# A change to a kernel

A Trainium2 kernel in raw Bass. Each change is traced through the code before it is run; then its result is given, and at the end why.

## The inputs

From the reference program:

~~~python
kernel_name = 'mk_decoder_preln_d1_seqx_r4_104d21'
~~~

The reference program's inputs, by name, type and shape:

~~~text
x: float32 [8, 512, 256]
ctx_1024: float32 [8, 512, 256]
mask_BxSxS2_ik1: int32 [8, 512, 512]
L0_attn_ln_g: float32 [256]
L0_attn_ln_b: float32 [256]
L0_attn_w_qkvb: float32 [256, 1024]
L0_attn_b_qkvb: float32 [1024]
L0_attn_w_out: float32 [256, 256]
L0_attn_b_out: float32 [256]
L0_xattn_gamma: float32 [256]
L0_xattn_beta: float32 [256]
L0_ffn_ln_g: float32 [256]
L0_ffn_ln_b: float32 [256]
L0_ffn_w1: float32 [1024, 256]
L0_ffn_w2: float32 [256, 1024]
~~~

## The kernel

This version passes the check below. Parts that the changes do not touch are left out, as marked.

~~~python
import math
from contextlib import ExitStack
import numpy as np
import concourse.bass as bass
from concourse import mybir
F32 = mybir.dt.float32
BF16 = mybir.dt.bfloat16
I32 = mybir.dt.int32
ALU = mybir.AluOpType
ACT = mybir.ActivationFunctionType
AX = mybir.AxisListType
P = 128
B, S, D = 8, 512, 256
NH, HD = 16, 16
NW = S // P
NT = B * NW
DC = D // P
FF = 1024
FC = FF // P
CH = 8
NCH = P // CH
HE = HD + 1
SEG = 128
LN_EPS = 1e-5
NORM_EPS = 1e-6
NEG = -9000000000000000.0
ROUND = 12582912.0
BITS = 31
def quantile_ranks(n):
    at = np.float32(1.0 - 0.005) * np.float32(n - 1)
    low, high = np.floor(at), np.ceil(at)
    weight = np.float32(at - low)
    return n - int(low), n - int(high), float(np.float32(1) - weight), float(weight)
class Chain:
    def __init__(self, engine, sem):
        self.engine, self.sem, self.k = engine, sem, 0
    def issue(self, instruction):
        self.k += 1
        instruction.then_inc(self.sem, 1)
        return self.k
    def need(self, place):
        self.engine.wait_ge(self.sem, place)
    def __call__(self, instruction):
        self.need(self.issue(instruction))
    def restart(self):
        self.engine.sem_clear(self.sem)
        self.k = 0
def decoder(nc, x, ctx, mask, ln_g, ln_b, w_qkvb, b_qkvb, w_out, b_out, x_gamma, x_beta,
# ... lines 49 to 53 left out
    def row(v):
        return v.rearrange("(a n) -> a n", a=1)
    def column(v):
        return v.rearrange("(c p) -> p c", p=P)
    def everywhere(v):
        return v.rearrange("(a n) -> a n", a=1).broadcast_to([P, v.shape[0]])
    with ExitStack() as stack:
        def sb(name, shape, dt=F32):
            return stack.enter_context(nc.sbuf_tensor(name, shape, dt))
        def sem(name):
            return stack.enter_context(nc.semaphore(name))
        xs = sb("xs", [P, NT, D])
        ident = sb("ident", [P, P])
        ident_b = sb("ident_b", [P, P], BF16)
        ones = sb("ones", [P, P])
# ... lines 69 to 82 left out
        nT = [sb(f"nT{k}", [P, DC, P]) for k in range(2)]
        ARENA = NT * FF
        arena = sb("arena", [P, ARENA])
        at = [0]
        def take(n):
            at[0] += n
            assert at[0] <= ARENA
            return arena[:, at[0] - n:at[0]]
        projn = take(3 * B * D).rearrange("p (s b n) -> p s b n", s=3, b=B)
# ... lines 92 to 101 left out
        un = take(P * HD)
        att = take(NH * P)
        sq_tmp = uscaled
        wraw = [arena[:, k * 2 * FF:(k + 1) * 2 * FF].rearrange("p (c n) -> p c n", c=(FC, DC)[k]) for k in range(2)]
        at[0] = 0
# ... lines 107 to 118 left out
        at[0] = 0
        g = take(NT * FF).rearrange("p (n f) -> p n f", n=NT)
        y = arena[:, ARENA - NT * D:ARENA].rearrange("p (n d) -> p n d", n=NT)
        WORK = 7744
        work = sb("work", [P, WORK])
        def take_work(n):
            at[0] += n
            assert at[0] <= WORK, at[0]
            return work[:, at[0] - n:at[0]]
        at[0] = 0
        wq_s = take_work(DC * 4 * D).rearrange("p (c n) -> p c n", c=DC)
        wo_s = take_work(DC * D).rearrange("p (c n) -> p c n", c=DC)
        bias_s = take_work(4 * D)
        qT = take_work(DC * 2 * P).rearrange("p (h e t) -> p h e t", h=DC, e=2)
        kT = take_work(DC * P).rearrange("p (h t) -> p h t", h=DC)
        kst = take_work(D)
        sblk = take_work(B * DC * P).rearrange("p (b h n) -> p b h n", b=B, h=DC)
        sraw = take_work(D)
        same_head = take_work(P)
        on = take_work(D)
        kk_c = [take_work(CH) for _ in range(2)]
        err = [take_work(HD) for _ in range(2)]
        dif = [take_work(HD) for _ in range(2)]
        probe, pool_probe = (take_work(1)[0:1, :] for _ in range(2))
        oT = take_work(D).rearrange("p (c n) -> p c n", c=DC)
# ... lines 144 to 147 left out
        at[0] = 0
# ... lines 149 to 152 left out
        hqT = [take_work(FF // 2).bitcast(BF16) for _ in range(2)]
        junk = take_work(NT * FF // SEG * 2).bitcast(mybir.dt.uint8)
        m8 = [take_work(8 * FC) for _ in range(2)]
        v_i = sb("v_i", [P, 1], I32)
        c_i = sb("c_i", [P, 1], I32)
        bit_i = sb("bit_i", [P, 1], I32)
        keep_i = sb("keep_i", [P, 1], I32)
        cnt = sb("cnt", [P, 1])
        acc = sb("acc", [P, 1])
        acc2 = sb("acc2", [P, 2])
        row2b = sb("row2b", [1, 2])
        flag2 = sb("flag2", [P, 2], I32)
        top2 = sb("top2", [P, 2])
        row2 = sb("row2", [1, 2])
        lowv = sb("lowv", [P, 1])
        amax = sb("amax", [P, 1])
        sq_s = sb("sq_s", [P, 2])
        deq = sb("deq", [P, 2])
        flag = sb("flag", [P, 2], I32)
        ps = [stack.enter_context(nc.psum_tensor(f"ps{k}", [P, 512], F32)) for k in range(4)]
        psT = [stack.enter_context(nc.psum_tensor(f"psT{k}", [P, 512], F32)) for k in range(2)]
        psX = stack.enter_context(nc.psum_tensor("psX", [P, 512], F32))
        psY = stack.enter_context(nc.psum_tensor("psY", [P, 512], F32))
        psO = [psX[:, 0:D], psY[:, 0:D]]
        turn_ps, sw_ps, qk_ps, o_ps = psT[0], psT[1], psY, psX
# ... lines 178 to 182 left out
         upd_out, up_ready, un_T, un_out, kn_copied) = [sem(n) for n in (
             "biases_ready xn_ready xn_T nT_ready nT_used proj_out head_T heads_out knorm_done staged chunk_done "
             "upd_out up_ready un_T un_out kn_copied").split()]
        (qk_out, kst_ready, s_mm, s_out, s_masked, s_added, att_mm, att_out, att_masked, o_mm, on_ready, on_T,
         oT_ready, xr_ready, w_mm, x_out) = [sem(n) for n in (
             "qk_out kst_ready s_mm s_out s_masked s_added att_mm att_out att_masked o_mm on_ready on_T "
             "oT_ready xr_ready w_mm x_out").split()]
        ctx_in = [sem(f"ctx_in{k}") for k in range(2)]
        (b_done, ctx_T, ctxT_ready, q_ready, q_T, qT_ready, logit_mm, logit_ready, prob_ready,
# ... lines 192 to 203 left out
        scale_ready = [sem(f"scale_ready{k}") for k in range(2)]
        C = 2
        block = stack.enter_context(nc.Block())
        def settle(engine, n=7):
            engine.wait_ge(consts, n)
        def flat(ap):
            return ap.rearrange("p a n -> p (a n)")
        @block.sync
        def _(sp):
            for w in range(NW):
                sp.dma_start(xs[:, w * B:(w + 1) * B, :], x_v[:, w]).then_inc(x_in, 16)
            sp.dma_start(wq_s, w_qkvb.rearrange("(c p) n -> p c n", p=P)).then_inc(w_in, 16)
            sp.dma_start(wo_s, w_out.rearrange("(c p) n -> p c n", p=P)).then_inc(w_in, 16)
            sp.dma_start(bias_s[0:1, 0:3 * D], row(b_qkvb)[:, D:4 * D]).then_inc(w_in, 16)
            sp.dma_start(bias_s[0:1, 3 * D:4 * D], row(b_out)).then_inc(w_in, 16)
            for c in range(DC):
                sp.dma_start(lng_s[:, c:c + 1], ln_g[c * P:(c + 1) * P].rearrange("(p a) -> p a", a=1)).then_inc(w_in, 16)
                sp.dma_start(lnb_s[:, c:c + 1], ln_b[c * P:(c + 1) * P].rearrange("(p a) -> p a", a=1)).then_inc(w_in, 16)
                sp.dma_start(qb_s[:, c:c + 1], b_qkvb[c * P:(c + 1) * P].rearrange("(p a) -> p a", a=1)).then_inc(w_in, 16)
                sp.dma_start(kb_s[:, c:c + 1], b_qkvb[D + c * P:D + (c + 1) * P].rearrange("(p a) -> p a", a=1)).then_inc(w_in, 16)
            sp.dma_start(wraw[0], w1.rearrange("(c p) n -> p c n", p=P)).then_inc(wraw_in, 16)
            sp.dma_start(wraw[1], w2.rearrange("(c p) n -> p c n", p=P)).then_inc(wraw_in, 16)
            sp.wait_ge(x_out, NT + C)
            for t, vec in ((xg_s, x_gamma), (xb_s, x_beta), (fg_s, f_g), (fb_s, f_b)):
                sp.dma_start(t[:, :], everywhere(vec)).then_inc(const_in, 16)
            with sp.Fori(0, B // 2) as bp:
                for k in range(2):
                    b = bp * 2 + k
                    sp.wait_ge(b_done, b - 1 + C)
                    sp.dma_start(ctx_s[k], ctx_v[:, bass.ds(b, 1)].rearrange("p a k d -> p (a k) d")).then_inc(ctx_in[k], 16)
                    sp.dma_start(mask_s[k], mask_v[:, bass.ds(b, 1)].rearrange("p a w t -> p (a w) t")).then_inc(ctx_in[k], 16)
            with sp.Fori(0, NW) as w:
                with sp.Fori(0, B) as b:
                    sp.wait_ge(out_ready, w * B + b + 1 + C)
                    sp.dma_start(out_v[:, bass.ds(w, 1), bass.ds(b, 1)].rearrange("p a c d -> p (a c) d"),
                                 xs[:, bass.ds(w * B + b, 1), :]).then_inc(stored, 16)
            sp.wait_ge(stored, 16 * NT)
        @block.gpsimd
        def _(pool):
            nc.gpsimd.memset(ident[:, :], 0.0).then_inc(pool_own, 1)
            nc.gpsimd.memset(ones[:, :], 1.0).then_inc(consts, 1)
            nc.gpsimd.memset(nstate, 0.0).then_inc(consts, 1)
            nc.gpsimd.memset(upd_c[1], 0.0).then_inc(consts, 1)
            nc.gpsimd.memset(hk[:, (2 * P - 1) * HD:], 0.0).then_inc(consts, 1)
            nc.gpsimd.memset(sblk.rearrange("p b h n -> p (b h n)"), 0.0).then_inc(consts, 1)
            nc.gpsimd.memset(same_head, 1.0).then_inc(pool_own, 1)
            pool.wait_ge(pool_own, 2)
            blocks = same_head.rearrange("p (h i) -> p h i", h=NH // DC)
            nc.gpsimd.affine_select(out=blocks, in_=blocks, compare_op=ALU.is_ge, fill=0.0, base=0,
                                    pattern=[[-HD, NH // DC], [0, HD]], channel_multiplier=1).then_inc(pool_own, 1)
            pool.wait_ge(pool_own, 3)
            nc.gpsimd.affine_select(out=blocks, in_=blocks, compare_op=ALU.is_ge, fill=0.0, base=HD - 1,
                                    pattern=[[HD, NH // DC], [0, HD]], channel_multiplier=-1).then_inc(pool_own, 1)
            nc.gpsimd.affine_select(out=ident[:, :], in_=ident[:, :], compare_op=ALU.not_equal, fill=1.0,
                                    base=0, pattern=[[-1, P]], channel_multiplier=1).then_inc(consts, 1)
            pool.wait_ge(consts, 6)
            nc.gpsimd.tensor_copy(ident_b[:, :], ident[:, :]).then_inc(consts, 1)
            pool.wait_ge(pool_own, 4)
            G = nc.gpsimd
            for s in (staged, upd_out, s_added):
# ... lines 264 to 266 left out
            def stage(p, c):
                G.tensor_copy(key_c[p], hk[:, bass.ds(c * (CH * HD), CH * HD)])
                G.tensor_copy(beta_c[p], hb[:, bass.ds(c * (CH * HD), CH * HD)])
                G.tensor_copy(kk_c[p], hg[:, bass.ds(c * CH, CH)])
                own(G.tensor_copy(prods[p][:, :, :, HD:HE].rearrange("p t i j -> p (t i j)"),
                                  hv[:, bass.ds(c * (CH * HD), CH * HD)]))
                pool.sem_inc(staged, 1)
            def after_chunk(w, cp, p, more):
                g = w * NCH + cp * 2 + p
                pool.wait_ge(chunk_done, g + 1)
                own(G.tensor_copy(hv[:, bass.ds((g % (2 * NCH)) * (CH * HD), CH * HD)], upd_c[p]))
                pool.sem_inc(upd_out, 1)
                if more:
                    stage(p, (g + 2) % (2 * NCH))
            def tile_masks(o):
                pool.wait_ge(att_out, 4 * o + 8)
                own(G.tensor_copy(pool_probe, same_head[0:1, 0:1]))
                heads = att.rearrange("p (h t) -> p h t", h=NH)
                G.affine_select(out=heads, in_=heads, compare_op=ALU.is_ge, fill=0.0, base=0,
                                pattern=[[0, NH], [1, P]], channel_multiplier=-1).then_inc(att_masked, 1)
                pool.wait_ge(s_out, o + 1)
                both = sraw.rearrange("p (h n) -> p h n", h=DC)
                own(G.tensor_tensor(both, both, same_head.rearrange("p (a n) -> p a n", a=1).broadcast_to([P, DC, P]),
                                    ALU.mult))
                b = bass.ds(o % B, 1)
                old = sblk[:, b].rearrange("p a h n -> p (a h) n")
                G.tensor_tensor(old, old, both, ALU.add).then_inc(s_added, 1)
            def window_done(w):
                pool.wait_ge(un_T, w * 4 + C)
                G.tensor_tensor(uscaled.rearrange("p (t i) -> p t i", i=HD), hv[:, bass.ds((w % 2) * (P * HD), P * HD)].rearrange("p (t i) -> p t i", i=HD),
                                hr[:, bass.ds((w % 2) * P, P)].rearrange("p (t i) -> p t i", i=1).broadcast_to([P, P, HD]),
                                ALU.mult).then_inc(up_ready, 1)
                pool.wait_ge(up_ready, w + 1)
            def window(w, masks, last):
                first = 0
# ... lines 302 to 328 left out
        def shared_lanes(q, par):
            kept = (hk, hv, hb)[q // 4][:, bass.ds(par * (P * HD), P * HD)]
            d = 4 * (q % 4)
            return kept.rearrange("p (t n) -> p t n", n=HD)[:, :, d:d + 4]
        @block.scalar
        def _(act):
            A = nc.scalar
            own = Chain(act, act_own)
            for s in (nT_ready, proj_out, qk_out, on_ready, x_out, qT_ready, prob_ready, probT_ready, hqT_ready,
                      gabs, gq_ready, gqT_ready):
                act.sem_inc(s, C)
            for q in range(8):
# ... lines 341 to 343 left out
                else:
                    dst = flat(w2t[:, 2 * (q - 4):2 * (q - 4) + 2, :])
                A.activation(dst, ps[q % 4][:, :], ACT.Copy).then_inc(tern_out, 1)
            def root(number, n):
                act.wait_ge(sqrt_in, number)
                A.activation(tmp[1][:, 0:n], tmp[0][:, 0:n], ACT.Sqrt).then_inc(roots, 1)
            root(1, NT)
            root(2, NT)
            act.wait_ge(w_in, 16 * 12)
            act.wait_ge(biases_ready, 1)
            act.sem_inc(att_out, 4)
            def norm_and_turn(i, q, k):
                act.wait_ge(xn_T, q - 1 + C)
                settle(act, 1)
                A.activation(xn[k][:, :], flat(xs[:, bass.ds(i, 1), :]), ACT.Identity,
                             bias=mean[:, bass.ds(i, 1)], scale=scale1[:, bass.ds(i, 1)]).then_inc(xn_ready, 1)
            def scaled_by_feature(q, k):
                act.wait_ge(xn_T, q + 1 + C)
                act.wait_ge(nT_used, q - 1 + C)
                for c in range(DC):
                    last = A.activation(nT[k][:, c, :], turn_ps[:, c * P:(c + 1) * P], ACT.Identity,
                                        bias=lnb_s[:, c:c + 1], scale=lng_s[:, c:c + 1])
                last.then_inc(nT_ready, 1)
            def project(w, q0):
                with act.Fori(0, B // 2) as bp:
                    for k in range(2):
                        i, q = w * B + bp * 2 + k, q0 + bp * 2 + k
                        norm_and_turn(i, q, k)
                        scaled_by_feature(q, k)
                        act.wait_ge(nT_used, q + 1 + C)
                        settle(act, 2)
                        b = bass.ds(bp * 2 + k, 1)
                        A.activation(projn[:, 0:2, b, :].rearrange("p s a n -> p s (a n)"),
                                     ps[2 * k][:, :].rearrange("p (s n) -> p s n", s=2), ACT.Copy)
                        A.activation(flat(projn[:, 2, b, :]), ps[2 * k + 1][:, 0:D], ACT.Sigmoid).then_inc(proj_out, 1)
            def heads(w):
                for q in range(12):
                    act.wait_ge(head_T, w * 12 + q + 1)
                    settle(act, 1 + q % 6)
                    A.activation(shared_lanes(q, w % 2), ps[q % 4][:, :].rearrange("p (d t) -> p t d", d=4),
                                 ACT.Copy).then_inc(heads_out, 1)
                act.wait_ge(sqrt_in, 2 + w + 1)
                A.activation(tmp[1][:, :], tmp[0][:, :], ACT.Sqrt).then_inc(roots, 1)
            def outputs(w, q0):
                for q in range(4):
                    act.wait_ge(un_T, w * 4 + q + 1 + C)
                    A.activation(un.rearrange("p (n d) -> p n d", d=HD)[:, :, 4 * q:4 * q + 4],
                                 ps[q][:, :].rearrange("p (d n) -> p n d", d=4), ACT.Copy).then_inc(un_out, 1)
                def queries_and_keys(o):
                    for hc in range(DC):
                        for e in range(2):
                            A.activation(qT[:, hc, e, :], qk_ps[:, hc * P:(hc + 1) * P], ACT.Identity,
                                         bias=qbias[:, hc, e:e + 1], scale=parity[:, e:e + 1])
                        last = A.activation(kT[:, hc, :], qk_ps[:, (DC + hc) * P:(DC + hc + 1) * P], ACT.Identity,
                                            bias=kb_s[:, hc:hc + 1])
                    last.then_inc(qk_out, 1)
                def tile(b, k, ahead=2):
                    o, q = w * B + b, q0 + b
                    for r in range(4):
                        act.wait_ge(att_mm, 4 * o + r + 1)
                        A.activation(att[:, r * 512:(r + 1) * 512], ps[r][:, :], ACT.Copy).then_inc(att_out, 1)
                    act.wait_ge(s_mm, o + C)
                    A.activation(kst, flat(kn[:, bass.ds(b, 1), :]), ACT.Copy).then_inc(kst_ready, 1)
                    if ahead > 0:
                        scaled_by_feature(q + 1, 1 - k)
                    A.activation(xn[k][:, :], flat(xs[:, bass.ds(o, 1), :]), ACT.Identity,
                                 bias=shift1[:, bass.ds(o, 1)], scale=rstd[:, bass.ds(o, 1)]).then_inc(xr_ready, 1)
                    if ahead > 0:
                        act.wait_ge(nT_used, q + 2 + C)
                        queries_and_keys(o + 1)
                    act.wait_ge(o_mm, o + 1)
                    A.activation(on, o_ps[:, 0:D], ACT.Copy).then_inc(on_ready, 1)
                    act.wait_ge(on_T, o + 1)
                    A.activation(flat(oT), turn_ps[:, 0:D], ACT.Copy).then_inc(oT_ready, 1)
                    if ahead > 1:
                        norm_and_turn(o + 2, q + 2, k)
                    act.wait_ge(s_mm, o + 1 + C)
                    act.wait_ge(s_added, o + C)
                    A.activation(sraw, o_ps[:, 0:D], ACT.Copy).then_inc(s_out, 1)
                    act.wait_ge(w_mm, o + 1)
                    own(A.activation(probe, sw_ps[0:1, 0:1], ACT.Copy))
                    A.activation(flat(xs[:, bass.ds(o, 1), :]), sw_ps[:, 0:D], ACT.Copy).then_inc(x_out, 1)
                norm_and_turn(w * B, q0, 0)
                scaled_by_feature(q0, 0)
                norm_and_turn(w * B + 1, q0 + 1, 1)
                act.wait_ge(nT_used, q0 + 1 + C)
                queries_and_keys(w * B)
                with act.Fori(0, B // 2 - 1) as bp:
                    own.restart()
                    for k in range(2):
                        tile(bp * 2 + k, k)
                own.restart()
                tile(B - 2, 0, ahead=1)
                tile(B - 1, 1, ahead=0)
            project(0, 0)
            heads(0)
            with act.Fori(1, NW) as w:
                own.restart()
                act.wait_ge(proj_out, w * B + C)
                settle(act, 1)
                own(A.activation(kn.rearrange("p b n -> p (b n)"), projn[:, 0].rearrange("p b n -> p (b n)"), ACT.Copy))
# ... lines 445 to 503 left out
        def _(v):
            V = nc.vector
# ... lines 506 to 508 left out
            def newton(dst, t, r, m, chain=own):
                chain(V.reciprocal(dst, r))
                chain(V.tensor_tensor(m, dst, dst, ALU.mult))
                chain(V.tensor_tensor(m, m, t, ALU.mult))
                chain(V.tensor_scalar(m, m, -0.5, 1.5, ALU.mult, ALU.add))
                chain(V.tensor_tensor(dst, dst, m, ALU.mult))
            T = [t[:, 0:NT] for t in tmp]
            def inv_sqrt(dst, var, number):
                V.tensor_scalar(T[0], var, LN_EPS, None, ALU.add).then_inc(sqrt_in, 1)
                v.wait_ge(roots, number)
                newton(dst, T[0], T[1], T[3])
            def tile_stats(src):
                with v.Fori(0, NT) as n:
                    own.restart()
                    own(V.bn_stats(flat(stats[:, bass.ds(n, 1), :]), flat(src[:, bass.ds(n, 1), :])))
                own.restart()
            def mean_var(mu, var, m):
                a, b = stats[:, :, 1], stats[:, :, 4]
                own(V.tensor_tensor(mu, a, b, ALU.add))
                own(V.tensor_scalar(mu, mu, 0.5, None, ALU.mult))
                own(V.tensor_tensor(m, a, b, ALU.subtract))
                own(V.tensor_tensor(m, m, m, ALU.mult))
                own(V.tensor_tensor(var, stats[:, :, 2], stats[:, :, 5], ALU.add))
                own(V.tensor_scalar(m, m, 0.25, None, ALU.mult))
                own(V.tensor_scalar(var, var, 1.0 / D, None, ALU.mult))
                own(V.tensor_tensor(var, var, m, ALU.add))
            def twice_normed(number):
                mean_var(mean[:, :], T[2], T[3])
                inv_sqrt(rstd[:, :], T[2], number)
                own(V.tensor_tensor(T[0], rstd[:, :], rstd[:, :], ALU.mult))
                own(V.tensor_tensor(T[2], T[0], T[2], ALU.mult))
                inv_sqrt(scale1[:, :], T[2], number + 1)
                own(V.tensor_tensor(scale1[:, :], scale1[:, :], rstd[:, :], ALU.mult))
            v.wait_ge(wraw_in, 32)
            for k in range(2):
                wr = wraw[k].rearrange("p c n -> p (c n)")
                own(V.tensor_reduce(wsum[:, k:k + 1], wr, AX.X, ALU.add, apply_absolute_value=True))
            v.wait_ge(consts, 7)
            V.tensor_copy(acc2[:, :], wsum[:, :]).then_inc(abs_ready, 1)
            v.wait_ge(abs_sum, 1)
            own(V.tensor_scalar(gam[:, :], psX[:, 0:2], 1.0 / (FF * D), 1e-5, ALU.mult, ALU.add))
# ... lines 550 to 561 left out
            own(V.tensor_tensor(mean[:, :], mean[:, :], scale1[:, :], ALU.mult))
            own(V.tensor_scalar(mean[:, :], mean[:, :], -1.0, None, ALU.mult))
            heads_of = ident[:, :].rearrange("p (h e d) -> p e h d", e=2, d=HD)
            v.wait_ge(w_in, 16 * 12)
            for e in range(2):
                own(V.tensor_reduce(parity[:, e:e + 1], heads_of[:, e], AX.XY, ALU.add))
                own(V.tensor_scalar(qbias[:, :, e], qb_s, parity[:, e:e + 1], None, ALU.mult))
            v.sem_inc(biases_ready, 1)
            def key_norms(w, wait_un=True):
                par = w % 2
                v.wait_ge(heads_out, 12 * (w + 1))
                if wait_un:
                    v.wait_ge(un_T, 4 * (w - 1) + C)
# ... lines 575 to 692 left out
            def candidates(ab, m, n, n_seg, chain):
                for s in range(n_seg - 1):
                    V.max(m[:, 8 * s:8 * s + 8], ab[:, s * SEG:(s + 1) * SEG])
                s = n_seg - 1
                chain(V.max(m[:, 8 * s:8 * s + 8], ab[:, s * SEG:(s + 1) * SEG]))
                chain(V.tensor_copy(cand[:, bass.ds(n * (8 * n_seg), 8 * n_seg)], m[:, 0:8 * n_seg]))
# ... lines 699 to 731 left out
            def across(part_s, whole_s, n, chain):
                V.tensor_copy(acc2[:, :], top2[:, :]).then_inc(part_s, 1)
                v.wait_ge(whole_s, n)
                chain(V.tensor_reduce(row2[:, :], psX[0:1, 0:2 * P].rearrange("p (a n) -> p a n", a=2), AX.X, ALU.max))
                V.tensor_copy(row2b[:, :], row2[:, :]).then_inc(part_s, 1)
                v.wait_ge(whole_s, n + 1)
            def low_value(chain):
                chain(V.tensor_copy(lowv[:, :], psX[:, 0:1]))
                chain(V.copy_predicated(lowv[:, :], keep_i[:, :], v_i[:, :].bitcast(F32)))
# ... lines 741 to 810 left out
            with v.Fori(0, NT // 2) as n2:
                own.restart()
                for k in range(2):
# ... lines 814 to 819 left out
                    xt = flat(xs[:, bass.ds(n, 1), :])
                    V.scalar_tensor_tensor(xt, psO[k], deq[:, 1:2], xt, ALU.mult, ALU.add).then_inc(out_ready, 1)
            own.restart()
        @block.tensor
        def _(pe):
            M = nc.tensor
            for s in (b_done, un_T, nT_used, s_mm, xn_T, q_T, logit_mm, prob_T, pv_ready, hq_T, up_mm, gq_T, down_mm):
                pe.sem_inc(s, C)
            pe.wait_ge(abs_ready, 1)
            pe.wait_ge(consts, 7)
            M.matmul(psX[:, 0:2], ones[:, :], acc2[:, :], start=True, stop=True).then_inc(abs_sum, 1)
            for q in range(8):
                pe.wait_ge(tern_ready, 1 + q // 4)
# ... lines 833 to 840 left out
                    last = M.transpose(ps[q % 4][:, r * P:(r + 1) * P], src, ident[:, :])
                last.then_inc(tern_T, 1)
            pe.wait_ge(tern_out, 8)
            pe.wait_ge(w_in, 16 * 12)
            def turn(q, k):
                pe.wait_ge(xn_ready, q + 1)
                pe.wait_ge(nT_ready, q + C)
                for c in range(DC):
                    last = M.transpose(turn_ps[:, c * P:(c + 1) * P], xn[k][:, c * P:(c + 1) * P], ident[:, :])
                last.then_inc(xn_T, 1)
            def project(w, q0, banks_free=None):
                with pe.Fori(0, B // 2) as bp:
                    for k in range(2):
                        i, q = w * B + bp * 2 + k, q0 + bp * 2 + k
                        turn(q, k)
                        pe.wait_ge(nT_ready, q + 1 + C)
                        pe.wait_ge(proj_out, i - 1 + C)
                        if banks_free:
                            banks_free()
                        for bank, first, n in ((ps[2 * k], 0, 2 * D), (ps[2 * k + 1], 2 * D, D)):
                            M.matmul(bank[:, 0:n], ones[0:1, :], bias_s[0:1, first:first + n], start=True, stop=False)
                            for c in range(DC):
                                last = M.matmul(bank[:, 0:n], nT[k][:, c, :], wq_s[:, c, D + first:D + first + n],
                                                start=False, stop=c == DC - 1)
                        last.then_inc(nT_used, 1)
            def heads(w):
                pe.wait_ge(proj_out, (w + 1) * B + C)
                for q in range(12):
                    if q >= 4:
                        pe.wait_ge(heads_out, w * 12 + q - 3)
                    for r in range(4):
                        lanes = projn[:, q // 4].rearrange("p b (h d) -> p d (b h)", d=HD)[:, 4 * (q % 4) + r]
                        last = M.transpose(ps[q % 4][:, r * P:(r + 1) * P], lanes, ident[:, :])
                    last.then_inc(head_T, 1)
            def outputs(w, q0, heads_before):
                pe.wait_ge(up_ready, w + 1)
                pe.wait_ge(heads_out, heads_before)
                for q in range(4):
                    for r in range(4):
# ... lines 880 to 882 left out
                def queries_and_keys(b, k):
                    o, q = w * B + b, q0 + b
                    turn(q, k)
                    pe.wait_ge(nT_ready, q + 1 + C)
                    pe.wait_ge(qk_out, o + C)
                    for m in range(2 * DC):
                        for c in range(DC):
                            last = M.matmul(qk_ps[:, m * P:(m + 1) * P], wq_s[:, c, m * P:(m + 1) * P], nT[k][:, c, :],
                                            start=c == 0, stop=c == DC - 1)
                    last.then_inc(nT_used, 1)
                def tile(b, k, more=True):
                    o = w * B + b
                    pe.wait_ge(qk_out, o + 1 + C)
                    for r in range(4):
                        pe.wait_ge(att_out, 4 * o + r + 1)
                        rows = slice(32 * r, 32 * r + 32)
                        for hc in range(DC):
                            last = M.matmul(ps[r][:, hc * 2 * P:(hc + 1) * 2 * P], kT[rows, hc, :],
                                            qT[rows, hc, :, :].rearrange("p e t -> p (e t)"), start=True, stop=True)
                        last.then_inc(att_mm, 1)
                    pe.wait_ge(s_out, o)
                    pe.wait_ge(s_added, o + C)
                    for hc in range(DC):
                        for e in range(2):
                            M.matmul(o_ps[:, hc * P:(hc + 1) * P], qT[:, hc, e, :], flat(sblk[:, bass.ds(b, 1), hc, :]),
                                     start=hc == 0 and e == 0, stop=False, skip_group_check=True)
                    if more:
                        queries_and_keys(b + 1, 1 - k)
                    pe.wait_ge(att_masked, o + 1)
                    pe.wait_ge(un_out, 4 * (w + 1))
                    for r in range(4):
                        for hc in range(DC):
                            for e in range(2):
                                head = (NH // DC) * hc + 2 * r + e
                                at_ = r * 512 + (2 * hc + e) * P
                                last = M.matmul(o_ps[:, head * HD:(head + 1) * HD], att[:, at_:at_ + P],
                                                un[:, bass.ds(b * D + head * HD, HD)], start=False, stop=True,
                                                skip_group_check=True)
                    last.then_inc(o_mm, 1)
                    pe.wait_ge(x_out, o + C)
                    pe.wait_ge(xr_ready, o + 1)
                    M.matmul(sw_ps[:, 0:D], ones[0:1, :], bias_s[0:1, 3 * D:4 * D], start=True, stop=False)
                    M.matmul(sw_ps[:, 0:D], ident[:, :], xn[k][:, :], start=False, stop=False)
                    pe.wait_ge(on_ready, o + 1 + C)
                    for c in range(DC):
                        last = M.transpose(turn_ps[:, c * P:(c + 1) * P], on[:, c * P:(c + 1) * P], ident[:, :])
                    last.then_inc(on_T, 1)
                    pe.wait_ge(kst_ready, o + 1)
                    for hc in range(DC):
                        last = M.matmul(o_ps[:, hc * P:(hc + 1) * P], kst[:, hc * P:(hc + 1) * P],
                                        un[:, bass.ds(b * D + hc * P, P)], start=True, stop=True)
                    last.then_inc(s_mm, 1)
                    pe.wait_ge(oT_ready, o + 1)
                    for c in range(DC):
                        last = M.matmul(sw_ps[:, 0:D], oT[:, c, :], wo_s[:, c, :], start=False, stop=c == DC - 1)
                    last.then_inc(w_mm, 1)
# ... lines 939 to 941 left out
                        tile(bp * 2 + k, k)
                tile(B - 2, 0)
                tile(B - 1, 1, more=False)
            project(0, 0)
            heads(0)
            with pe.Fori(1, NW) as w:
                def banks_free():
                    pe.wait_ge(heads_out, 12 * w)
                    pe.wait_ge(att_out, (w - 1) * (4 * B) + 4)
                project(w, w * (2 * B) - B, banks_free)
                heads(w)
                outputs(w - 1, w * (2 * B), 12 * (w + 1))
            outputs(NW - 1, NW * (2 * B) - B, 12 * NW)
            pe.wait_ge(x_out, NT + C)
            with pe.Fori(0, B // 2) as bp:
                for k in range(2):
                    b = bp * 2 + k
                    pe.wait_ge(ctx_in[k], (bp + 1) * 32)
                    pe.wait_ge(probT_ready, b * NW + C)
                    for c in range(DC):
                        for t in range(NW):
# ... lines 963 to 992 left out
            def combine(part_s, whole_s):
                with pe.Fori(0, BITS + 1) as r:
                    pe.wait_ge(part_s, r + 1)
                    M.matmul(psX[:, 0:1], ones[:, :], acc2[:, 0:1], start=True, stop=True).then_inc(whole_s, 1)
                pe.wait_ge(part_s, BITS + 2)
                for c in range(2):
                    last = M.transpose(psX[0:1, c * P:(c + 1) * P], acc2[:, c:c + 1], ident[:, :])
                last.then_inc(whole_s, 1)
                pe.wait_ge(part_s, BITS + 3)
                M.matmul(psX[:, 0:2], ones[0:1, :], row2b[0:1, :], start=True, stop=True).then_inc(whole_s, 1)
            def quantile(k):
                combine(part[k], whole[k])
                pe.wait_ge(part[k], BITS + 4)
                left_out = pe.value_load(flag2[0:1, k:k + 1])
                with pe.If(left_out > 0):
                    combine(slow_part[k], slow_whole[k])
# ... lines 1009 to 1040 left out
NAMES = ["x", "ctx_1024", "mask_BxSxS2_ik1", "L0_attn_ln_g", "L0_attn_ln_b", "L0_attn_w_qkvb",
         "L0_attn_b_qkvb", "L0_attn_w_out", "L0_attn_b_out", "L0_xattn_gamma", "L0_xattn_beta",
         "L0_ffn_ln_g", "L0_ffn_ln_b", "L0_ffn_w1", "L0_ffn_w2"]
def kernel(**inputs):
# ... lines 1045 to 1048 left out
    for name in NAMES:
        a = np.ascontiguousarray(inputs[name])
        arrays[f"in_{name}"] = a
        args.append(nc.dram_tensor(f"in_{name}", a.shape, mybir.dt.from_np(a.dtype), kind="ExternalInput").ap())
    out = nc.dram_tensor("out", (B, S, D), F32, kind="ExternalOutput").ap()
# ... lines 1054 to 1057 left out
~~~

## The check

Each version is built for the chip and then run in the instruction-level simulator with its race detector on. The run must end, and the outputs must be finite and agree with the reference within bounds. A version can fail by a data race, a semaphore race, a deadlock, NaN or inf, wrong values, a read of memory that it has not written, or a refusal by the build. The simulator fills memory that was never written with NaN and refuses most reads of bytes that still belong to an earlier tile.

## Change 1, to the kernel above

~~~diff
--- before.py
+++ after.py
@@ -119,7 +119,7 @@
         at[0] = 0
         g = take(NT * FF).rearrange("p (n f) -> p n f", n=NT)
         y = arena[:, ARENA - NT * D:ARENA].rearrange("p (n d) -> p n d", n=NT)
-        WORK = 7744
+        WORK = 7900
         work = sb("work", [P, WORK])
         def take_work(n):
             at[0] += n
@@ -128,14 +128,15 @@
         at[0] = 0
         wq_s = take_work(DC * 4 * D).rearrange("p (c n) -> p c n", c=DC)
         wo_s = take_work(DC * D).rearrange("p (c n) -> p c n", c=DC)
-        bias_s = take_work(4 * D)
+        bias_s = take_work(3 * D)
         qT = take_work(DC * 2 * P).rearrange("p (h e t) -> p h e t", h=DC, e=2)
         kT = take_work(DC * P).rearrange("p (h t) -> p h t", h=DC)
         kst = take_work(D)
+        ust = take_work(2 * D).rearrange("p (e n) -> p e n", e=2)
+        sst = take_work(D).rearrange("p (h n) -> p h n", h=DC)
         sblk = take_work(B * DC * P).rearrange("p (b h n) -> p b h n", b=B, h=DC)
         sraw = take_work(D)
         same_head = take_work(P)
-        on = take_work(D)
         kk_c = [take_work(CH) for _ in range(2)]
         err = [take_work(HD) for _ in range(2)]
         dif = [take_work(HD) for _ in range(2)]
@@ -153,22 +154,27 @@
         hqT = [take_work(FF // 2).bitcast(BF16) for _ in range(2)]
         junk = take_work(NT * FF // SEG * 2).bitcast(mybir.dt.uint8)
         m8 = [take_work(8 * FC) for _ in range(2)]
-        v_i = sb("v_i", [P, 1], I32)
-        c_i = sb("c_i", [P, 1], I32)
-        bit_i = sb("bit_i", [P, 1], I32)
-        keep_i = sb("keep_i", [P, 1], I32)
-        cnt = sb("cnt", [P, 1])
-        acc = sb("acc", [P, 1])
-        acc2 = sb("acc2", [P, 2])
-        row2b = sb("row2b", [1, 2])
-        flag2 = sb("flag2", [P, 2], I32)
-        top2 = sb("top2", [P, 2])
-        row2 = sb("row2", [1, 2])
-        lowv = sb("lowv", [P, 1])
-        amax = sb("amax", [P, 1])
-        sq_s = sb("sq_s", [P, 2])
-        deq = sb("deq", [P, 2])
-        flag = sb("flag", [P, 2], I32)
+        small = sb("small", [P, 24])
+        at[0] = 0
+        def few(n, dt=F32, rows=P):
+            at[0] += n
+            return small[0:rows, at[0] - n:at[0]].bitcast(dt)
+        v_i = few(1, I32)
+        c_i = few(1, I32)
+        bit_i = few(1, I32)
+        keep_i = few(1, I32)
+        cnt = few(1)
+        acc = few(1)
+        acc2 = few(2)
+        row2b = few(2, rows=1)
+        flag2 = few(2, I32)
+        top2 = few(2)
+        row2 = few(2, rows=1)
+        lowv = few(1)
+        amax = few(1)
+        sq_s = few(2)
+        deq = few(2)
+        flag = few(2, I32)
         ps = [stack.enter_context(nc.psum_tensor(f"ps{k}", [P, 512], F32)) for k in range(4)]
         psT = [stack.enter_context(nc.psum_tensor(f"psT{k}", [P, 512], F32)) for k in range(2)]
         psX = stack.enter_context(nc.psum_tensor("psX", [P, 512], F32))
@@ -183,9 +189,9 @@
          upd_out, up_ready, un_T, un_out, kn_copied) = [sem(n) for n in (
              "biases_ready xn_ready xn_T nT_ready nT_used proj_out head_T heads_out knorm_done staged chunk_done "
              "upd_out up_ready un_T un_out kn_copied").split()]
-        (qk_out, kst_ready, s_mm, s_out, s_masked, s_added, att_mm, att_out, att_masked, o_mm, on_ready, on_T,
+        (qk_out, kst_ready, s_mm, s_out, s_masked, s_added, att_mm, att_out, att_masked, o_mm, ust_ready,
          oT_ready, xr_ready, w_mm, x_out) = [sem(n) for n in (
-             "qk_out kst_ready s_mm s_out s_masked s_added att_mm att_out att_masked o_mm on_ready on_T "
+             "qk_out kst_ready s_mm s_out s_masked s_added att_mm att_out att_masked o_mm ust_ready "
              "oT_ready xr_ready w_mm x_out").split()]
         ctx_in = [sem(f"ctx_in{k}") for k in range(2)]
         (b_done, ctx_T, ctxT_ready, q_ready, q_T, qT_ready, logit_mm, logit_ready, prob_ready,
@@ -204,7 +210,7 @@
         scale_ready = [sem(f"scale_ready{k}") for k in range(2)]
         C = 2
         block = stack.enter_context(nc.Block())
-        def settle(engine, n=7):
+        def settle(engine, n=8):
             engine.wait_ge(consts, n)
         def flat(ap):
             return ap.rearrange("p a n -> p (a n)")
@@ -214,8 +220,8 @@
                 sp.dma_start(xs[:, w * B:(w + 1) * B, :], x_v[:, w]).then_inc(x_in, 16)
             sp.dma_start(wq_s, w_qkvb.rearrange("(c p) n -> p c n", p=P)).then_inc(w_in, 16)
             sp.dma_start(wo_s, w_out.rearrange("(c p) n -> p c n", p=P)).then_inc(w_in, 16)
-            sp.dma_start(bias_s[0:1, 0:3 * D], row(b_qkvb)[:, D:4 * D]).then_inc(w_in, 16)
-            sp.dma_start(bias_s[0:1, 3 * D:4 * D], row(b_out)).then_inc(w_in, 16)
+            sp.dma_start(bias_s[0:1, :], row(b_qkvb)[:, D:4 * D]).then_inc(w_in, 16)
+            sp.dma_start(bias_s[32:33, 0:D], row(b_out)).then_inc(w_in, 16)
             for c in range(DC):
                 sp.dma_start(lng_s[:, c:c + 1], ln_g[c * P:(c + 1) * P].rearrange("(p a) -> p a", a=1)).then_inc(w_in, 16)
                 sp.dma_start(lnb_s[:, c:c + 1], ln_b[c * P:(c + 1) * P].rearrange("(p a) -> p a", a=1)).then_inc(w_in, 16)
@@ -246,6 +252,7 @@
             nc.gpsimd.memset(upd_c[1], 0.0).then_inc(consts, 1)
             nc.gpsimd.memset(hk[:, (2 * P - 1) * HD:], 0.0).then_inc(consts, 1)
             nc.gpsimd.memset(sblk.rearrange("p b h n -> p (b h n)"), 0.0).then_inc(consts, 1)
+            nc.gpsimd.memset(ust.rearrange("p e n -> p (e n)"), 0.0).then_inc(consts, 1)
             nc.gpsimd.memset(same_head, 1.0).then_inc(pool_own, 1)
             pool.wait_ge(pool_own, 2)
             blocks = same_head.rearrange("p (h i) -> p h i", h=NH // DC)
@@ -256,7 +263,7 @@
                                     pattern=[[HD, NH // DC], [0, HD]], channel_multiplier=-1).then_inc(pool_own, 1)
             nc.gpsimd.affine_select(out=ident[:, :], in_=ident[:, :], compare_op=ALU.not_equal, fill=1.0,
                                     base=0, pattern=[[-1, P]], channel_multiplier=1).then_inc(consts, 1)
-            pool.wait_ge(consts, 6)
+            pool.wait_ge(consts, 7)
             nc.gpsimd.tensor_copy(ident_b[:, :], ident[:, :]).then_inc(consts, 1)
             pool.wait_ge(pool_own, 4)
             G = nc.gpsimd
@@ -280,7 +287,7 @@
                     stage(p, (g + 2) % (2 * NCH))
             def tile_masks(o):
                 pool.wait_ge(att_out, 4 * o + 8)
-                own(G.tensor_copy(pool_probe, same_head[0:1, 0:1]))
+                own(G.tensor_tensor(pool_probe, same_head[0:1, 0:1], same_head[0:1, 0:1], ALU.mult))
                 heads = att.rearrange("p (h t) -> p h t", h=NH)
                 G.affine_select(out=heads, in_=heads, compare_op=ALU.is_ge, fill=0.0, base=0,
                                 pattern=[[0, NH], [1, P]], channel_multiplier=-1).then_inc(att_masked, 1)
@@ -334,7 +341,7 @@
         def _(act):
             A = nc.scalar
             own = Chain(act, act_own)
-            for s in (nT_ready, proj_out, qk_out, on_ready, x_out, qT_ready, prob_ready, probT_ready, hqT_ready,
+            for s in (nT_ready, proj_out, qk_out, x_out, qT_ready, prob_ready, probT_ready, hqT_ready,
                       gabs, gq_ready, gqT_ready):
                 act.sem_inc(s, C)
             for q in range(8):
@@ -354,7 +361,6 @@
             act.sem_inc(att_out, 4)
             def norm_and_turn(i, q, k):
                 act.wait_ge(xn_T, q - 1 + C)
-                settle(act, 1)
                 A.activation(xn[k][:, :], flat(xs[:, bass.ds(i, 1), :]), ACT.Identity,
                              bias=mean[:, bass.ds(i, 1)], scale=scale1[:, bass.ds(i, 1)]).then_inc(xn_ready, 1)
             def scaled_by_feature(q, k):
@@ -365,23 +371,32 @@
                                         bias=lnb_s[:, c:c + 1], scale=lng_s[:, c:c + 1])
                 last.then_inc(nT_ready, 1)
             def project(w, q0):
-                with act.Fori(0, B // 2) as bp:
+                def tile(b, k, ahead=2):
+                    q = q0 + b
+                    if ahead > 0:
+                        scaled_by_feature(q + 1, 1 - k)
+                    act.wait_ge(nT_used, q + 1 + C)
+                    settle(act, 2 + k)
+                    b_ = bass.ds(b, 1)
+                    A.activation(projn[:, 0:2, b_, :].rearrange("p s a n -> p s (a n)"),
+                                 ps[2 * k][:, :].rearrange("p (s n) -> p s n", s=2), ACT.Copy)
+                    A.activation(flat(projn[:, 2, b_, :]), ps[2 * k + 1][:, 0:D], ACT.Copy).then_inc(proj_out, 1)
+                    if ahead > 1:
+                        norm_and_turn(w * B + b + 2, q + 2, k)
+                norm_and_turn(w * B, q0, 0)
+                norm_and_turn(w * B + 1, q0 + 1, 1)
+                scaled_by_feature(q0, 0)
+                with act.Fori(0, B // 2 - 1) as bp:
                     for k in range(2):
-                        i, q = w * B + bp * 2 + k, q0 + bp * 2 + k
-                        norm_and_turn(i, q, k)
-                        scaled_by_feature(q, k)
-                        act.wait_ge(nT_used, q + 1 + C)
-                        settle(act, 2)
-                        b = bass.ds(bp * 2 + k, 1)
-                        A.activation(projn[:, 0:2, b, :].rearrange("p s a n -> p s (a n)"),
-                                     ps[2 * k][:, :].rearrange("p (s n) -> p s n", s=2), ACT.Copy)
-                        A.activation(flat(projn[:, 2, b, :]), ps[2 * k + 1][:, 0:D], ACT.Sigmoid).then_inc(proj_out, 1)
+                        tile(bp * 2 + k, k)
+                tile(B - 2, 0, ahead=1)
+                tile(B - 1, 1, ahead=0)
             def heads(w):
                 for q in range(12):
                     act.wait_ge(head_T, w * 12 + q + 1)
                     settle(act, 1 + q % 6)
                     A.activation(shared_lanes(q, w % 2), ps[q % 4][:, :].rearrange("p (d t) -> p t d", d=4),
-                                 ACT.Copy).then_inc(heads_out, 1)
+                                 ACT.Copy if q < 8 else ACT.Sigmoid).then_inc(heads_out, 1)
                 act.wait_ge(sqrt_in, 2 + w + 1)
                 A.activation(tmp[1][:, :], tmp[0][:, :], ACT.Sqrt).then_inc(roots, 1)
             def outputs(w, q0):
@@ -397,6 +412,14 @@
                         last = A.activation(kT[:, hc, :], qk_ps[:, (DC + hc) * P:(DC + hc + 1) * P], ACT.Identity,
                                             bias=kb_s[:, hc:hc + 1])
                     last.then_inc(qk_out, 1)
+                def operands(b):
+                    act.wait_ge(un_out, 4 * (w + 1))
+                    for e in range(2):
+                        A.activation(ust[:, e, :].rearrange("p (h e d) -> p e h d", e=2, d=HD)[:, e],
+                                     un[:, bass.ds(b * D, D)].rearrange("p (h e d) -> p e h d", e=2, d=HD)[:, e], ACT.Copy)
+                    act.wait_ge(s_added, w * B + C)
+                    A.activation(sst.rearrange("p h n -> p (h n)"), sblk[:, bass.ds(b, 1)].rearrange("p a h n -> p (a h n)"),
+                                 ACT.Copy).then_inc(ust_ready, 1)
                 def tile(b, k, ahead=2):
                     o, q = w * B + b, q0 + b
                     for r in range(4):
@@ -412,20 +435,21 @@
                         act.wait_ge(nT_used, q + 2 + C)
                         queries_and_keys(o + 1)
                     act.wait_ge(o_mm, o + 1)
-                    A.activation(on, o_ps[:, 0:D], ACT.Copy).then_inc(on_ready, 1)
-                    act.wait_ge(on_T, o + 1)
-                    A.activation(flat(oT), turn_ps[:, 0:D], ACT.Copy).then_inc(oT_ready, 1)
+                    A.activation(flat(oT), o_ps[:, 0:D], ACT.Copy).then_inc(oT_ready, 1)
+                    act.wait_ge(s_mm, o + 1 + C)
+                    act.wait_ge(s_added, o + C)
+                    A.activation(sraw, turn_ps[:, 0:D], ACT.Copy).then_inc(s_out, 1)
+                    if ahead > 0:
+                        operands(b + 1)
                     if ahead > 1:
                         norm_and_turn(o + 2, q + 2, k)
-                    act.wait_ge(s_mm, o + 1 + C)
-                    act.wait_ge(s_added, o + C)
-                    A.activation(sraw, o_ps[:, 0:D], ACT.Copy).then_inc(s_out, 1)
                     act.wait_ge(w_mm, o + 1)
                     own(A.activation(probe, sw_ps[0:1, 0:1], ACT.Copy))
                     A.activation(flat(xs[:, bass.ds(o, 1), :]), sw_ps[:, 0:D], ACT.Copy).then_inc(x_out, 1)
                 norm_and_turn(w * B, q0, 0)
+                norm_and_turn(w * B + 1, q0 + 1, 1)
                 scaled_by_feature(q0, 0)
-                norm_and_turn(w * B + 1, q0 + 1, 1)
+                operands(0)
                 act.wait_ge(nT_used, q0 + 1 + C)
                 queries_and_keys(w * B)
                 with act.Fori(0, B // 2 - 1) as bp:
@@ -543,7 +567,7 @@
             for k in range(2):
                 wr = wraw[k].rearrange("p c n -> p (c n)")
                 own(V.tensor_reduce(wsum[:, k:k + 1], wr, AX.X, ALU.add, apply_absolute_value=True))
-            v.wait_ge(consts, 7)
+            v.wait_ge(consts, 8)
             V.tensor_copy(acc2[:, :], wsum[:, :]).then_inc(abs_ready, 1)
             v.wait_ge(abs_sum, 1)
             own(V.tensor_scalar(gam[:, :], psX[:, 0:2], 1.0 / (FF * D), 1e-5, ALU.mult, ALU.add))
@@ -826,7 +850,7 @@
             for s in (b_done, un_T, nT_used, s_mm, xn_T, q_T, logit_mm, prob_T, pv_ready, hq_T, up_mm, gq_T, down_mm):
                 pe.sem_inc(s, C)
             pe.wait_ge(abs_ready, 1)
-            pe.wait_ge(consts, 7)
+            pe.wait_ge(consts, 8)
             M.matmul(psX[:, 0:2], ones[:, :], acc2[:, :], start=True, stop=True).then_inc(abs_sum, 1)
             for q in range(8):
                 pe.wait_ge(tern_ready, 1 + q // 4)
@@ -849,20 +873,26 @@
                     last = M.transpose(turn_ps[:, c * P:(c + 1) * P], xn[k][:, c * P:(c + 1) * P], ident[:, :])
                 last.then_inc(xn_T, 1)
             def project(w, q0, banks_free=None):
-                with pe.Fori(0, B // 2) as bp:
+                def tile(b, k, more=True):
+                    i, q = w * B + b, q0 + b
+                    if more:
+                        turn(q + 1, 1 - k)
+                    pe.wait_ge(nT_ready, q + 1 + C)
+                    pe.wait_ge(proj_out, i - 1 + C)
+                    if banks_free:
+                        banks_free()
+                    for bank, first, n in ((ps[2 * k], 0, 2 * D), (ps[2 * k + 1], 2 * D, D)):
+                        M.matmul(bank[:, 0:n], ones[0:1, :], bias_s[0:1, first:first + n], start=True, stop=False)
+                        for c in range(DC):
+                            last = M.matmul(bank[:, 0:n], nT[k][:, c, :], wq_s[:, c, D + first:D + first + n],
+                                            start=False, stop=c == DC - 1)
+                    last.then_inc(nT_used, 1)
+                turn(q0, 0)
+                with pe.Fori(0, B // 2 - 1) as bp:
                     for k in range(2):
-                        i, q = w * B + bp * 2 + k, q0 + bp * 2 + k
-                        turn(q, k)
-                        pe.wait_ge(nT_ready, q + 1 + C)
-                        pe.wait_ge(proj_out, i - 1 + C)
-                        if banks_free:
-                            banks_free()
-                        for bank, first, n in ((ps[2 * k], 0, 2 * D), (ps[2 * k + 1], 2 * D, D)):
-                            M.matmul(bank[:, 0:n], ones[0:1, :], bias_s[0:1, first:first + n], start=True, stop=False)
-                            for c in range(DC):
-                                last = M.matmul(bank[:, 0:n], nT[k][:, c, :], wq_s[:, c, D + first:D + first + n],
-                                                start=False, stop=c == DC - 1)
-                        last.then_inc(nT_used, 1)
+                        tile(bp * 2 + k, k)
+                tile(B - 2, 0)
+                tile(B - 1, 1, more=False)
             def heads(w):
                 pe.wait_ge(proj_out, (w + 1) * B + C)
                 for q in range(12):
@@ -900,12 +930,13 @@
                             last = M.matmul(ps[r][:, hc * 2 * P:(hc + 1) * 2 * P], kT[rows, hc, :],
                                             qT[rows, hc, :, :].rearrange("p e t -> p (e t)"), start=True, stop=True)
                         last.then_inc(att_mm, 1)
-                    pe.wait_ge(s_out, o)
-                    pe.wait_ge(s_added, o + C)
+                    pe.wait_ge(oT_ready, o)
+                    pe.wait_ge(ust_ready, o + 1)
                     for hc in range(DC):
                         for e in range(2):
-                            M.matmul(o_ps[:, hc * P:(hc + 1) * P], qT[:, hc, e, :], flat(sblk[:, bass.ds(b, 1), hc, :]),
+                            M.matmul(o_ps[:, hc * P:(hc + 1) * P], sst[:, hc, :], qT[:, hc, e, :],
                                      start=hc == 0 and e == 0, stop=False, skip_group_check=True)
+                    pe.wait_ge(s_out, o)
                     if more:
                         queries_and_keys(b + 1, 1 - k)
                     pe.wait_ge(att_masked, o + 1)
@@ -913,23 +944,18 @@
                     for r in range(4):
                         for hc in range(DC):
                             for e in range(2):
-                                head = (NH // DC) * hc + 2 * r + e
                                 at_ = r * 512 + (2 * hc + e) * P
-                                last = M.matmul(o_ps[:, head * HD:(head + 1) * HD], att[:, at_:at_ + P],
-                                                un[:, bass.ds(b * D + head * HD, HD)], start=False, stop=True,
-                                                skip_group_check=True)
+                                cols = slice(hc * P + 32 * r, hc * P + 32 * r + 32)
+                                last = M.matmul(o_ps[32 * r:32 * r + 32, hc * P:(hc + 1) * P], ust[:, e, cols],
+                                                att[:, at_:at_ + P], start=False, stop=True, skip_group_check=True)
                     last.then_inc(o_mm, 1)
                     pe.wait_ge(x_out, o + C)
+                    M.matmul(sw_ps[:, 0:D], ones[32:33, :], bias_s[32:33, 0:D], start=True, stop=False)
                     pe.wait_ge(xr_ready, o + 1)
-                    M.matmul(sw_ps[:, 0:D], ones[0:1, :], bias_s[0:1, 3 * D:4 * D], start=True, stop=False)
                     M.matmul(sw_ps[:, 0:D], ident[:, :], xn[k][:, :], start=False, stop=False)
-                    pe.wait_ge(on_ready, o + 1 + C)
-                    for c in range(DC):
-                        last = M.transpose(turn_ps[:, c * P:(c + 1) * P], on[:, c * P:(c + 1) * P], ident[:, :])
-                    last.then_inc(on_T, 1)
                     pe.wait_ge(kst_ready, o + 1)
                     for hc in range(DC):
-                        last = M.matmul(o_ps[:, hc * P:(hc + 1) * P], kst[:, hc * P:(hc + 1) * P],
+                        last = M.matmul(turn_ps[:, hc * P:(hc + 1) * P], kst[:, hc * P:(hc + 1) * P],
                                         un[:, bass.ds(b * D + hc * P, P)], start=True, stop=True)
                     last.then_inc(s_mm, 1)
                     pe.wait_ge(oT_ready, o + 1)
@@ -942,6 +968,7 @@
                         tile(bp * 2 + k, k)
                 tile(B - 2, 0)
                 tile(B - 1, 1, more=False)
+                pe.wait_ge(s_out, (w + 1) * B)
             project(0, 0)
             heads(0)
             with pe.Fori(1, NW) as w:
~~~

### Trace

1. Hunks in order.
- `WORK` 7744 to 7900; `bias_s` 3D; new `ust` (2D), `sst` (D); `on` gone.
- Sixteen small tensors become `few` slices of `small` [P, 24].
- `on_ready`, `on_T` gone; `ust_ready` new; `settle` default 8.
- `b_out` DMA goes to `bias_s[32:33, 0:D]`.
- Pool: `ust` memset on `consts`; wait 6 to 7; `pool_probe` by `tensor_tensor`.
- ACT: `settle` dropped in `norm_and_turn`; `project` pipelined; Sigmoid moves to `heads`; new `operands`; `oT` read from `o_ps`, `sraw` from `turn_ps`; prologue reordered.
- DVE and PE: `consts` 8.
- PE: `project` pipelined; output matmuls transposed using `sst`, `ust`; state matmul into `turn_ps`; `s_out` wait moved, one added at the end.

2. Space and counts. `work` changes by -256+512+256-256 = +256 while `WORK` grows 156. The printed takes sum to 2048+512+768+512+256+256+512+256+2048+256+128+16+32+32+2+256 = 7890, within 7900. The old sum was 7634, within 7744; lines 144 to 147 are left out. `few` totals 6+2+2+2+2+2+1+1+2+2+2 = 24, exact. `consts` increments: ones, nstate, upd_c, hk, sblk, ust, ident = 7, then ident_b = 8, which matches the waits.

3. Operands. `ones[32:33, :]` and `bias_s[32:33, 0:D]` both start at partition 32, and the DMA counts on `w_in` (192 waited). The outputs `o_ps[32r:32r+32, ...]` start at 0/32/64/96, with `lhsT` [128, 32]. The Trainium skill, "TensorE: Matmul & The Clock Gate", allows these tile positions when they follow the operands' start partitions.

4. Pipelined `project`, w=0, q0=0, C=2. ACT norms 0 and 1, then `scaled_by_feature(0)` needs `xn_T` 3, which PE `turn(0)` gives. PE `turn(1)` needs `nT_ready` 3, so `turn_ps` has been read. ACT tile 0 runs `scaled_by_feature(1)` (`xn_T` 4, `nT_used` 2). PE projects 0 (`nT_used` 3), ACT copies, then `norm_and_turn(2)` needs `xn_T` 3, so `xn[0]` is free. `turn(2)` needs `xn_ready` 3 and `nT_ready` 4, both posted. Tile 6 scales 7, tile 7 only copies. Banks `ps[2k]` are guarded by `proj_out >= i-1+C`. No cycle forms and the 8 counts per window are unchanged.

5. Sigmoid. `heads` q=8..11 reads `projn[:, 2]` transposed; an elementwise function commutes with the transpose.

6. Values in `o_ps`. `sst[:, hc, :].T @ qT[:, hc, e, :]` gives [feature, t], summed over the parity halves. Only hc=0, e=0 has `start`; by the Trainium skill, "PSUM — Partial Sum Buffer", that clears the whole bank's bits on all four quadrants, so hc=1, e=0 overwrites and the rest add. `ust[:, e, cols]` holds `un` in parity-e columns and memset zeros in the others, so head 8hc+2r+e lands in partitions 32r+16e onward. `o_ps[:, 0:D]` is then [feature, (hc, t)], the layout of `oT`.

7. `o_ps` order. Tile o writes after `oT_ready >= o`, the increment on the copy of tile o-1. ACT reads after `o_mm >= o+1`. Both directions are closed by those lines.

8. `ust`, `sst`. `operands(b+1)` is issued after `act.wait_ge(o_mm, o + 1)`, and matmuls end in program order, so tile o's reads are over. PE reads after `ust_ready >= o+1`; eight increments per window keep that count right. The increment sits on the last of three ACT instructions, the `sst` copy. `operands(0)` follows ACT's `o_mm` wait of the previous window. The memset is ordered by PE's `consts` 8, which precedes `xn_T`. `sblk[b]` was last added at tile o-8, and `s_added >= w*B + C` covers it if `s_added` is primed with C in lines left out; the printed `act.wait_ge(s_added, o + C)` at o=0 needs the same priming. Pool's next add waits `s_out >= o+1`, posted after the copy.

9. `turn_ps` in `outputs`: who reads before the state matmul overwrites? PE tile o does `turn(q+1)`, then waits `nT_ready >= q+2+C` in `queries_and_keys`, so the scaled read is complete before the `s_mm` write. In tile 7 that wait was made in tile 6, and `s_out >= o` covers the `sraw` read. `turn(q+1)` follows `s_out >= o`. The last read is covered by `pe.wait_ge(s_out, (w + 1) * B)`.

10. `xn[k]` in `outputs`. The residual write at tile o needs `turn(q)` done; `scaled_by_feature(q)` waited for it. For k=1 at tile 1, `norm_and_turn(w*B+1)` data is turned in PE tile 0, and `scaled_by_feature(q+1)` waited `xn_T`. The other direction: `norm_and_turn(o + 2, q + 2, k)` overwrites `xn[k]`, which PE reads in `M.matmul(sw_ps, ident, xn[k])`. The old guard `on_T` is gone. The new `act.wait_ge(s_mm, o + 1 + C)` precedes the overwrite, and `s_mm` is posted by a matmul later than that read, so this closes.

11. Deadlock in `outputs`, o=0. PE needs `ust_ready` 1 (prologue; `un_out` 4 posted by ACT earlier). `turn(q+1)` needs `xn_ready`, prologue. ACT tile 0 posts `kst_ready` (`s_mm` 2), scales, posts `xr_ready`, waits `nT_used`, which PE gives. `o_mm` 1, `oT_ready` 1, `s_mm` 3, `s_out` 1, `operands(1)`, norm of q+2 (`xn_T >= q+1+C`, met). PE tile 1 waits `att_out` 5 to 8, `oT_ready` 1, `ust_ready` 2, `s_out` 1, then `xn_ready` for q+2, all posted without further PE work. `w_mm` needs only `oT_ready`. `s_added >= o+C` needs pool tile o-1, which needs `s_out >= o`.

12. Same-engine neighbours. `operands(0)` reads `un`, written by ACT, behind `un_out`. The two `ust` copies write interleaved, disjoint columns. The removed `settle(act, 1)` guarded no data that the norm reads; it lay between the `xn_T` wait and the `xn` write. Write after write on `xn[k]`: the residual write follows the norm via `xn_T`, and the norm follows the residual via `s_mm` after `xr_ready`. Prologue `norm_and_turn(1)` waits `xn_T >= q0+C`, the previous section's last turn. Semaphore side: `xn_ready` now increments twice in a row, as PE waits `q0+1`; ACT increments arrive in queue order from one engine. The Trainium skill does not say how a detector treats that.

13. `small`. The slices are disjoint, so access order per name is unchanged. Most users are left out. The `pool_probe` instruction reads written `same_head`.

14. Weighing. No printed line gives a certain fault. The riskiest new access is the overwrite of `xn[k]` and the `sraw` read of `turn_ps`, closed by `act.wait_ge(s_mm, o + 1 + C)` and `pe.wait_ge(s_out, o)`. Remaining risks are space in unprinted lines and the increments after the dropped `settle`. The forecast is a pass.

Verdict before the run: it passes the check (chance of passing: 62 in 100).

### Result

The version passed the check.

## Why change 1 passed

A near version failed with a data race:

~~~text
PsumBankConflict: PSUM bank conflict (core 0): PE WRITE(ps0) and the earlier PE WRITE(ps0) both use PSUM bank 0, partitions 0-31, and nothing orders them: the earlier instruction is PE instruction #38 and engine PE is only synchronized with PE instructions through #35. PSUM collision: two Tensor Engine matmuls from different row tiles (stationary operands at SBUF partitions 0 and 32, tiling mode 32x128) write the same PSUM bank quadrant (partitions 0-127 and 0-127) without ordering. The PE array runs different row tiles of one tiling mode concurrently; on trn2 this is NRT error 1004 (PSUM_COLLISION) at 4 or more fp32 columns per matmul and silently wrong sums at 1-2 columns.
[cut]
~~~

From that version to this one (the hunks that bear on the fault; 7 others are left out):

~~~diff
--- before.py
+++ after.py
@@ -129,5 +129,5 @@
         wq_s = take_work(DC * 4 * D).rearrange("p (c n) -> p c n", c=DC)
         wo_s = take_work(DC * D).rearrange("p (c n) -> p c n", c=DC)
-        bias_s = take_work(D)
+        bias_s = take_work(3 * D)
         qT = take_work(DC * 2 * P).rearrange("p (h e t) -> p h e t", h=DC, e=2)
         kT = take_work(DC * P).rearrange("p (h t) -> p h t", h=DC)
@@ -216,7 +221,6 @@
             sp.dma_start(wq_s, w_qkvb.rearrange("(c p) n -> p c n", p=P)).then_inc(w_in, 16)
             sp.dma_start(wo_s, w_out.rearrange("(c p) n -> p c n", p=P)).then_inc(w_in, 16)
-            for r in range(3):
-                sp.dma_start(bias_s[32 * r:32 * r + 1, :], row(b_qkvb)[:, (r + 1) * D:(r + 2) * D]).then_inc(w_in, 16)
-            sp.dma_start(bias_s[96:97, :], row(b_out)).then_inc(w_in, 16)
+            sp.dma_start(bias_s[0:1, :], row(b_qkvb)[:, D:4 * D]).then_inc(w_in, 16)
+            sp.dma_start(bias_s[32:33, 0:D], row(b_out)).then_inc(w_in, 16)
             for c in range(DC):
                 sp.dma_start(lng_s[:, c:c + 1], ln_g[c * P:(c + 1) * P].rearrange("(p a) -> p a", a=1)).then_inc(w_in, 16)
@@ -878,9 +882,8 @@
                     if banks_free:
                         banks_free()
-                    for s, bank, first in ((0, ps[2 * k], 0), (1, ps[2 * k], D), (2, ps[2 * k + 1], 0)):
-                        M.matmul(bank[:, first:first + D], ones[32 * s:32 * s + 1, :], bias_s[32 * s:32 * s + 1, :],
-                                 start=True, stop=False)
+                    for bank, first, n in ((ps[2 * k], 0, 2 * D), (ps[2 * k + 1], 2 * D, D)):
+                        M.matmul(bank[:, 0:n], ones[0:1, :], bias_s[0:1, first:first + n], start=True, stop=False)
                         for c in range(DC):
-                            last = M.matmul(bank[:, first:first + D], nT[k][:, c, :], wq_s[:, c, (s + 1) * D:(s + 2) * D],
+                            last = M.matmul(bank[:, 0:n], nT[k][:, c, :], wq_s[:, c, D + first:D + first + n],
                                             start=False, stop=c == DC - 1)
                     last.then_inc(nT_used, 1)
~~~

The easiest place to break is the set of K=1 bias matmuls, because the change moves a bias row off partition 0. The rule comes from the message and from the Trainium skill, "PSUM — Partial Sum Buffer": TensorE writes from different row tiles of one tiling mode into one bank and quadrant collide, and queue order does not separate them.

The near version seeded `ps[2 * k]` twice, with `ones[32 * s:32 * s + 1, :]` for s=0 and s=1. Those stationary operands start at partitions 0 and 32, both write partitions 0-127 of `ps0` for k=0, and no wait lies between them. This matches the message; the earlier write, #38, is likely the s=0 bias matmul.

Here `sp.dma_start(bias_s[0:1, :], row(b_qkvb)[:, D:4 * D])` keeps all three projection biases on partition 0 of a `3 * D` buffer. Each bank gets one seed, `M.matmul(bank[:, 0:n], ones[0:1, :], bias_s[0:1, first:first + n], ...)`, as in the kernel before the change.

The new `ones[32:33, :]` matmul writes `sw_ps`. The other printed writes there, from `ident` and `oT[:, c, :]`, span all 128 partitions, and `pe.wait_ge(x_out, o + C)` orders it after the copy-out of the previous tile. The `ust` matmuls into `o_ps` differ by column tile, which that page allows. A chip run of this version: not run.

The trace in hindsight. One word of step 12 is false: the two `ust` copies are not interleaved, since they write the separate halves `ust[:, 0, :]` and `ust[:, 1, :]`; they are disjoint, as the step says, so its conclusion holds. The totals recount: 7890 of 7900, 24, `consts` 8, `w_in` 192. Steps 7 to 11 decided it, closing `o_ps`, `ust`, `sst`, `turn_ps` and `xn[k]` with printed waits.

Step 3 left a gap. It tested `ones[32:33, :]` for a legal tile position but did not ask which other row tiles write `sw_ps` or `ps[2 * k]`, the hazard that failed the near version. Step 14 did not rank it.

Steps 2, 8 and 13 rested on left-out lines: further takes from `work`, the priming of `s_added`, and the users of `small`. The pass settles these for the build and, on the paths executed, for the simulator, along with step 12's doubt about consecutive `xn_ready` increments.

To carry over. When a change moves a matmul's small-K stationary operand to another 32-partition start, list every matmul that writes the same PSUM bank and quadrant. Two row tiles of one tiling mode need separate banks or quadrants, or a wait or an explicit drain between them.
